# A change to a kernel

A Trainium2 kernel in Tile. Each change is traced through the code before it is run; then its result is given, and at the end why.

## The inputs

From the reference program:

~~~python
kernel_name = 'mk_gnn_resnorm_d2_gnn_r8_10e588'
~~~

The reference program's inputs, by name, type and shape:

~~~text
x: float32 [2500, 256]
src: int32 [82500]
dst: int32 [82500]
edge_type_8: int32 [82500]
edge_weight1: float32 [82500, 1]
L0_gnn_basis: float32 [2, 8, 256, 256]
L0_gnn_coeff: float32 [2, 8, 8]
L0_gnn_bias: float32 [2, 256]
L1_gnn_W_in: float32 [256, 256]
L1_gnn_b_in: float32 [256]
L1_gnn_W_agg: float32 [3, 256, 256]
L1_gnn_W_self: float32 [3, 256, 256]
L1_gnn_b_hid: float32 [3, 256]
L1_gnn_W_out: float32 [256, 256]
L1_gnn_b_out: float32 [256]
~~~

## The kernel

This version passes the check below. Lines that stand in the diff are not repeated here, as marked.

~~~python
import math
from contextlib import ExitStack
import numpy as np
import concourse.bass as bass
import concourse.tile as tile
from concourse import mybir
from concourse._compat import with_exitstack
F32 = mybir.dt.float32
F16 = mybir.dt.float16
I32 = mybir.dt.int32
AF = mybir.ActivationFunctionType
OP = mybir.AluOpType
AX = mybir.AxisListType
PSUM = bass.MemoryType.PSUM
DRAM = bass.MemoryType.DRAM
P = 128
N = 2500
E = 82500
D = 256
R = 8
B = 8
EPS = 1e-5
# ... lines 23 to 59 stand in the diff
    mv = pool.tile([P, nc.vector.BN_AGGR_DIM], F32, name="mv")
    nc.vector.bn_aggr(mv[:n], st[:n])
    sd = pool.tile([P, 1], F32, name="sd")
    nc.scalar.activation(sd[:n], mv[:n, 1:2], AF.Sqrt, bias=eps[:n])
    nc.vector.reciprocal(sd[:n], sd[:n])
    nc.vector.tensor_scalar(y[:n], y[:n], mv[:n, 0:1], sd[:n], op0=OP.subtract, op1=OP.mult)
def general(ctx, tc, x, srcT, dstT, etT, nrmT, wr_d, bias, w_in, b_in, w_agg, w_self, b_hid,
            w_out, b_out, out, x_d, h_d, x1_d):
    nc = tc.nc
    one = ctx.enter_context(tc.tile_pool(name="g_one", bufs=1))
    two = ctx.enter_context(tc.tile_pool(name="g_two", bufs=2))
    ps_s = ctx.enter_context(tc.tile_pool(name="g_ps_s", bufs=1, space=PSUM))
    ps_o = ctx.enter_context(tc.tile_pool(name="g_ps_o", bufs=1, space=PSUM))
    H = NT // 2
    iota = one.tile([P, H * P], F32, name="g_iota")
    nc.gpsimd.iota(iota, pattern=[[1, H * P]], base=0, channel_multiplier=0,
                   allow_small_or_imprecise_dtypes=True)
    iop = one.tile([P, 1], F32, name="g_iop")
    nc.gpsimd.iota(iop, pattern=[[0, 1]], base=0, channel_multiplier=1,
                   allow_small_or_imprecise_dtypes=True)
    ident = one.tile([P, P], F32, name="g_ident")
    nc.vector.tensor_scalar(ident, iota[:, :P], iop, None, op0=OP.is_equal)
    eps = one.tile([P, 1], F32, name="g_eps")
    nc.vector.memset(eps, EPS)
    zero = one.tile([P, 2 * D], F32, name="g_zero")
    nc.vector.memset(zero, 0.0)
    ones = one.tile([P, D], F32, name="g_ones")
    nc.vector.memset(ones, 1.0)
    src = one.tile([P, NCH], I32, name="g_src")
    nc.sync.dma_start(src, srcT)
    rel = one.tile([P, NCH], I32, name="g_rel")
    nc.sync.dma_start(rel, etT)
    dst_i = one.tile([P, NCH], I32, name="g_dsti")
    nc.sync.dma_start(dst_i, dstT)
    nrm = one.tile([P, NCH], F32, name="g_nrm")
    nc.sync.dma_start(nrm, nrmT)
    dst = one.tile([P, NCH], F32, name="g_dst")
    nc.vector.tensor_copy(dst, dst_i)
    dst_i = one.tile([P, NCH], I32, name="g_srcr")
    nc.vector.tensor_scalar(dst_i, src, float(R), None, op0=OP.mult)
    nc.vector.tensor_add(rel, dst_i, rel)
    W0 = one.tile([P, 2, 2, R, D], F32, name="g_W0")
    for l in range(2):
        for h in range(2):
            nc.sync.dma_start(W0[:, l, h], wr_d[l, :, h * P:(h + 1) * P].rearrange("r p o -> p r o"))
    mats = [w_in] + [w[l] for l in range(3) for w in (w_agg, w_self)] + [w_out]
    W1 = one.tile([P, len(mats), 2, D], F32, name="g_W1")
    for k, m in enumerate(mats):
        nc.sync.dma_start(W1[:, k], m.rearrange("(h p) o -> p h o", p=P))
    rows = [bias[0], bias[1], b_in, b_hid[0], b_hid[1], b_hid[2], b_out]
    bb = one.tile([P, len(rows), D], F32, name="g_bb")
    for k, m in enumerate(rows):
        nc.sync.dma_start(bb[:, k], bcast_rows(m, D))
    deg = one.tile([P, NT], F32, name="g_deg")
    def transposed(y, n):
        pt = ps_o.tile([P, 2, P], F32, name="g_pt")
        for f in range(2):
            nc.tensor.transpose(pt[:, f, :n], y[:n, f * P:(f + 1) * P], ident[:n, :n])
        yT = two.tile([P, 2, P], F32, name="g_yT")
        nc.vector.tensor_copy(yT[:, :, :n], pt[:, :, :n])
        return yT
    def segment_sum(table, ix, weights, finish):
        for half in range(2):
            acc = ps_s.tile([P, H // 2, 2 * D], F32, name="g_acc")
            for k in range(H // 2):
                nc.tensor.matmul(acc[:, k], zero[:, :P], zero, start=True, stop=False, skip_group_check=True)
            def chunk(c, n):
                m = two.tile([P, 3], F32, name="g_m")
                nc.vector.tensor_scalar(m[:n, 0:1], dst[:n, c], -float(half * H * P), None, op0=OP.add)
                if weights:
                    nc.vector.tensor_copy(m[:n, 1:2], nrm[:n, c])
                else:
                    nc.vector.memset(m[:n, 1:2], 1.0)
                v = ones
                if table is not None:
                    o = two.tile([P, 1], I32, name="g_o")
                    nc.vector.tensor_copy(o[:n], ix[:n, c])
                    v = two.tile([P, D], F32, name="g_v")
                    nc.gpsimd.indirect_dma_start(
                        out=v[:n], out_offset=None, in_=table,
                        in_offset=bass.IndirectOffsetOnAxis(ap=o[:n, 0:1], axis=0))
                S = two.tile([P, H, P], F32, name="g_S")
                nc.vector.tensor_scalar(S[:n].rearrange("p a b -> p (a b)"), iota[:n], m[:n, 0:1], m[:n, 1:2],
                                        op0=OP.is_equal, op1=OP.mult)
                for k in range(H):
                    nc.tensor.matmul(acc[:, k // 2, (k % 2) * D:(k % 2 + 1) * D], S[:n, k], v[:n],
                                     start=False, stop=False, skip_group_check=True)
            with tc.For_i(0, NCH - 1, 1) as i:
                chunk(bass.ds(i, 1), P)
            chunk(slice(NCH - 1, NCH), LAST)
            for k in range(H):
                finish(half * H + k, acc[:, k // 2, (k % 2) * D:(k % 2 + 1) * D])
    def project(h):
        for t in range(NT):
            n = rows_of(t)
            y = two.tile([P, D], F32, name="g_y")
            nc.sync.dma_start(y[:n], h[t * P:t * P + n])
            yT = transposed(y, n)
            xr = two.tile([P, R, D], F32, name="g_xr")
            for r in range(0, R, 2):
                po = ps_o.tile([P, 2, D], F32, name="g_po")
                for q in range(2):
                    for f in range(2):
                        nc.tensor.matmul(po[:n, q], yT[:, f, :n], W0[:, layer, f, r + q], start=(f == 0), stop=(f == 1))
                nc.scalar.copy(xr[:n, r:r + 2], po[:n])
            nc.sync.dma_start(x_d[t * P:t * P + n], xr[:n])
    def product(ins, n, b):
        po = ps_o.tile([P, D], F32, name="g_pm")
        for k, (yT, m) in enumerate(ins):
            for f in range(2):
                nc.tensor.matmul(po[:n], yT[:, f, :n], W1[:, m, f], start=(k + f == 0),
                                 stop=(k == len(ins) - 1 and f == 1))
        z = two.tile([P, D], F32, name="g_z")
        nc.vector.tensor_add(z[:n], po[:n], bb[:n, b])
        return z
    def end_rel(t, acc):
        n = rows_of(t)
        y = two.tile([P, D], F32, name="g_y")
        nc.vector.tensor_add(y[:n], acc[:n], bb[:n, layer])
        if layer == 0:
            nc.scalar.activation(y[:n], y[:n], AF.Relu)
            nc.sync.dma_start(h_d[0][t * P:t * P + n], y[:n])
            return
        xt = two.tile([P, D], F32, name="g_xt")
        nc.sync.dma_start(xt[:n], x[t * P:t * P + n])
        nc.vector.tensor_add(y[:n], y[:n], xt[:n])
        layernorm(nc, two, y, n, eps)
        nc.sync.dma_start(x1_d[t * P:t * P + n], y[:n])
        z = product([(transposed(y, n), 0)], n, 2)
        nc.sync.dma_start(h_d[1][t * P:t * P + n], z[:n])
    for layer in range(2):
        project(h_d[0] if layer else x)
        segment_sum(x_d.rearrange("n r o -> (n r) o"), rel, True, end_rel)
    def end_degree(t, acc):
        nc.vector.tensor_scalar(deg[:, t:t + 1], acc[:, 0:1], 1.0, None, op0=OP.max)
    segment_sum(None, None, False, end_degree)
    nc.vector.reciprocal(deg, deg)
    def end_mean(t, acc):
        n = rows_of(t)
        y = two.tile([P, D], F32, name="g_y")
        nc.vector.tensor_scalar(y[:n], acc[:n], deg[:n, t:t + 1], None, op0=OP.mult)
        aT = transposed(y, n)
        xt = two.tile([P, D], F32, name="g_xt")
        nc.sync.dma_start(xt[:n], h_d[(layer + 1) % 2][t * P:t * P + n])
        hT = transposed(xt, n)
        z = product([(aT, 1 + 2 * layer), (hT, 2 + 2 * layer)], n, 3 + layer)
        nc.scalar.activation(z[:n], z[:n], AF.Relu)
        if layer < 2:
            nc.sync.dma_start(h_d[layer % 2][t * P:t * P + n], z[:n])
            return
        q = product([(transposed(z, n), 7)], n, 6)
        xt = two.tile([P, D], F32, name="g_xt")
        nc.sync.dma_start(xt[:n], x1_d[t * P:t * P + n])
        nc.vector.tensor_add(q[:n], q[:n], xt[:n])
        layernorm(nc, two, q, n, eps)
        nc.sync.dma_start(out[t * P:t * P + n], q[:n])
# ... lines 216 to 259 stand in the diff
    import concourse.bacc as _bacc
    import concourse.tile as _tile
    from concourse import mybir as _mybir
    from concourse.bass_utils import run_bass_kernel_spmd as _run
    nc = _bacc.Bacc("TRN2", target_bir_lowering=False, num_devices=1)
    arrays, args = {}, []
    def give(name, a):
        a = np.ascontiguousarray(a)
        arrays[f"in_{name}_dram"] = a
        args.append(nc.dram_tensor(f"in_{name}_dram", a.shape, _mybir.dt.from_np(a.dtype), kind="ExternalInput").ap())
    def columns(name, fill):
        a = np.asarray(inputs[name]).reshape(E)
        if fill:
            a = np.concatenate([a, np.repeat(a[-1:], NCH * P - E)])
        else:
            a = np.pad(a, (0, NCH * P - E))
        return a.reshape(NCH, P)
    give("x", inputs["x"])
    dst = columns("dst", True)
    give("src", columns("src", False).T)
# ... lines 280 to 291 stand in the diff
    with _tile.TileContext(nc) as tc:
        gnn_kernel(tc, *args, o)
    r = _run(nc, [arrays], core_ids=[0])
    return r.results[0]["out_0_dram"]
~~~

## The check

Each version is built for the chip and then run in the instruction-level simulator with its race detector on. The run must end, and the outputs must be finite and agree with the reference within bounds. A version can fail by a data race, a semaphore race, a deadlock, NaN or inf, wrong values, a read of memory that it has not written, or a refusal by the build. The simulator fills memory that was never written with NaN and refuses most reads of bytes that still belong to an earlier tile. Tile gives a tile its slot at its first write; tiles of one tag take their slots in the order in which the code first writes them, while other ready work may be reordered; a deadlock over slots is found when the kernel is built.

## Change 1, to the kernel above

~~~diff
--- before.py
+++ after.py
@@ -23,37 +23,62 @@
 NCH = -(-E // P)
 LAST = E - (NCH - 1) * P
 NT = -(-N // P)
-WD = 7
-GC = 18
-NG = -(-NCH // GC)
-AB = 25
-NAB = N // AB
-SUB = 4
-MARGIN = 4.8
+TRI = [(0, 7), (2, 12), (5, 16)]
+QUI = [(0, 7), (2, 12), (5, 16), (9, 20), (12, 25)]
+TW, QW = 16, 25
+NTRI, NQUI = NCH // 3, NCH // 5
+assert NTRI * 3 == NCH and NQUI * 5 == NCH
+GT = 8
+NG = -(-NTRI // GT)
+NPAD = N + 28
 DB = 512
 NDB = -(-N // DB)
+SC = 32.0
+SW = 256.0
+MARGIN = 4.8
+GA = 15
+SA = 8
+GAP = 24
+LAGA = 26
+PARTS = [(0, 6), (6, 12), (12, 16)]
+BATCH = [(250, 17), (450, 15), (578, 6)]
 def rows_of(t):
     return min(P, N - t * P)
-def windows():
+def group_tiles():
     mean = E / N
+    def dev(e):
+        t = e / E
+        return MARGIN * math.sqrt((E - N) * t * (1 - t)) + 40
     lo, hi = [], []
-    for c in range(NCH):
-        e0, e1 = c * P, min(c * P + P, E) - 1
-        def dev(e):
-            t = e / E
-            return MARGIN * math.sqrt((E - N) * t * (1 - t)) + 40
-        lo.append(max(0, math.floor((e0 - dev(e0)) / mean) - 1))
-        hi.append(min(N, math.ceil((e1 + dev(e1)) / mean) + 2))
+    for g in range(NG):
+        e0, e1 = g * GT * 3 * P, min((g + 1) * GT * 3 * P, E) - 1
+        lo.append(max(0, math.floor((e0 - dev(e0)) / mean) - 1) // P)
+        hi.append((min(N, math.ceil((e1 + dev(e1)) / mean) + 2) - 1) // P)
     return lo, hi
-LO, HI = windows()
-WMAX = max(h - l for l, h in zip(LO, HI))
+TLO, THI = group_tiles()
+NB = len(TRI) + len(QUI) + 1
 def shape_constants():
-    crow = np.array([LO, [h - l for l, h in zip(LO, HI)]], np.float32)
+    g = np.arange(NCH) // (GT * 3)
+    crow = np.stack([np.array(TLO)[g] * P, np.array(THI)[g] * P])
     p = np.arange(P)
-    ccol = np.concatenate([(p % WD)[:, None], (p[:, None] % 16 == np.arange(16)[None, :])], 1)
-    return crow, ccol.astype(np.float32)
+    ccol = np.concatenate([(p % TW)[:, None], (p[:, None] % 16 == np.arange(16)[None, :])], 1)
+    cmax = np.array([b for _, b in TRI] + [b for _, b in QUI] + [P])
+    cmin = np.array([a for a, _ in TRI] + [a for a, _ in QUI] + [0])
+    return crow.astype(np.float32), ccol.astype(np.float32), np.concatenate([cmin, cmax]).astype(np.float32)
 def bcast_rows(ap, n):
     return bass.AP(tensor=ap.tensor, offset=ap.offset, ap=[[0, P], [1, n]])
+class Steps:
+    def __init__(self):
+        self.work = {}
+        self.now = -1
+    def at(self, step, fn, *args):
+        assert step > self.now
+        self.work.setdefault(step, []).append((fn, args))
+    def run_until(self, step):
+        while self.now < step:
+            self.now += 1
+            for fn, args in self.work.pop(self.now, ()):
+                fn(*args)
 def layernorm(nc, pool, y, n, eps):
     st = pool.tile([P, nc.vector.BN_STATS_DIM], F32, name="st")
     nc.vector.bn_stats(st[:n], y[:n])
@@ -216,44 +241,597 @@
     for layer in range(3):
         segment_sum(h_d[(layer + 1) % 2], src, False, end_mean)
 @with_exitstack
-def gnn_kernel(ctx, tc, x, srcT, dstT, etT, nrmT, dst0, dstk, crow, ccol,
+def gnn_kernel(ctx, tc, x, srcT, dstT, etT, nrmT, dst3, dst5, dst5q, dstk, crow, ccol, cbnd,
                basis, coeff, bias, w_in, b_in, w_agg, w_self, b_hid, w_out, b_out, out):
     nc = tc.nc
     ctx.enter_context(tc.manual_schedule())
     dram = ctx.enter_context(tc.tile_pool(name="dram", bufs=1, space=DRAM))
     wr_d = dram.tile([2, R, D, D], F32, name="wr_d")
-    h_d = [dram.tile([N, D], F32, name="h_d%d"%k) for k in range(2)]
+    h1_d = dram.tile([N, D], F32, name="h1_d")
     x1_d = dram.tile([N, D], F32, name="x1_d")
-    x_d = dram.tile([N, R, D], F32, name="x_d")
-    fl = ctx.enter_context(tc.tile_pool(name="fl", bufs=1))
-    flag = fl.tile([1, 1], I32, name="flag")
-    nc.vector.memset(flag, 1)
-    with tc.tile_pool(name="prep", bufs=1) as prep, tc.tile_pool(name="pp", bufs=2, space=PSUM) as pp:
-        ccs = prep.tile([P, 17], F32, name="ccs")
-        nc.sync.dma_start(ccs, ccol)
-        ps_t=pp
-        for l in range(2):
-            cf = prep.tile([P, R], F32, name="cf")
-            for b in range(B):
-                nc.sync.dma_start(cf[b * 16:(b + 1) * 16], bass.AP(
-                    tensor=coeff.tensor, offset=coeff.offset + l * R * B + b,
-                    ap=[[0, 16], [B, R]]))
-            mix = prep.tile([P, R, 16], F32, name="mix")
-            nc.vector.tensor_mul(mix, cf[:, :, None].to_broadcast([P, R, 16]),
-                                 ccs[:, None, 1:17].to_broadcast([P, R, 16]))
-            bs = prep.tile([P, 16, D], F32, name="bs")
-            nc.sync.dma_start(bs, basis[l].rearrange("b (i k) o -> (b i) k o", k=16))
-            wo = prep.tile([P, 16, D], F32, name="wo")
-            for k in range(8):
-                pw = ps_t.tile([P, 2, D], F32, name="pt")
-                nc.tensor.matmul(pw, mix.rearrange("p r i -> p (r i)"), bs[:, 2 * k:2 * k + 2], start=True, stop=True)
-                nc.scalar.copy(wo[:, 2 * k:2 * k + 2], pw)
-            nc.sync.dma_start(wr_d[l].rearrange("r (i k) o -> (r i) k o", k=16), wo)
-    v = nc.values_load(flag[0:1, 0:1], min_val=0, max_val=1)
+    h2_d = dram.tile([N, D], F32, name="h2_d")
+    xr_d = dram.tile([N, R, D], F32, name="xr_d")
+    part_d = dram.tile([NDB, 2, P, DB], F32, name="part_d")
+    ideg_d = dram.tile([1, N], F32, name="ideg_d")
+    fl = ctx.enter_context(tc.tile_pool(name="fl", bufs=1, side="right"))
+    NF = 2 * NT + 2 * NB + 1
+    ok = fl.tile([P, NF], F32, name="ok")
+    bad = fl.tile([P, 1], I32, name="bad")
+    with ExitStack() as fast:
+        fast_path(fast, tc, x, srcT, dstT, etT, nrmT, dst3, dst5, dst5q, dstk, crow, ccol, cbnd,
+                  basis, coeff, bias, w_in, b_in, w_agg, w_self, b_hid, w_out, b_out, out,
+                  wr_d, h1_d, x1_d, part_d, ideg_d, ok)
+    with tc.tile_pool(name="end", bufs=1) as end, tc.tile_pool(name="ps_end", bufs=1, space=PSUM) as ps_end:
+        one = end.tile([P, P], F32, name="one")
+        nc.vector.memset(one, 1.0)
+        s = end.tile([P, 1], F32, name="s")
+        nc.vector.reduce_sum(s, ok, axis=AX.X)
+        ps = ps_end.tile([P, 1], F32, name="ps")
+        nc.tensor.matmul(ps, one, s, start=True, stop=True)
+        nc.vector.tensor_scalar(bad, ps, float(2 * N + P * 2 * NB + NDB), None, op0=OP.not_equal)
+    v = nc.values_load(bad[0:1, 0:1], min_val=0, max_val=1)
     with tc.If(v > 0):
         with ExitStack() as gctx:
             general(gctx, tc, x, srcT, dstT, etT, nrmT, wr_d, bias, w_in, b_in, w_agg, w_self, b_hid,
-                    w_out, b_out, out, x_d, h_d, x1_d)
+                    w_out, b_out, out, xr_d, [h1_d, h2_d], x1_d)
+def fast_path(ctx, tc, x, srcT, dstT, etT, nrmT, dst3, dst5, dst5q, dstk, crow, ccol, cbnd,
+              basis, coeff, bias, w_in, b_in, w_agg, w_self, b_hid, w_out, b_out, out,
+              wr_d, h1_d, x1_d, part_d, ideg_d, ok):
+    nc = tc.nc
+    keep = ctx.enter_context(tc.tile_pool(name="keep", bufs=1, side="right"))
+    AT = keep.tile([P, NT, NPAD], F16, name="AT")
+    ATz = AT.rearrange("p a b -> p (a b)").bitcast(F32)
+    const = ctx.enter_context(tc.tile_pool(name="const", bufs=1))
+    idx = const.tile([P, NCH], I32, name="idx")
+    HEAD = 48
+    nc.sync.dma_start(idx[:, :HEAD], srcT[:, :HEAD])
+    ident = const.tile([P, P], F32, name="ident")
+    iota = const.tile([P, P], F32, name="iota")
+    nc.gpsimd.iota(iota, pattern=[[1, P]], base=0, channel_multiplier=0,
+                   allow_small_or_imprecise_dtypes=True)
+    iop = const.tile([P, 1], F32, name="iop")
+    nc.gpsimd.iota(iop, pattern=[[0, 1]], base=0, channel_multiplier=1,
+                   allow_small_or_imprecise_dtypes=True)
+    ccs = const.tile([P, 17], F32, name="ccs")
+    eps = const.tile([P, 1], F32, name="eps")
+    ones = const.tile([P, P], F16, name="ones")
+    l0 = ctx.enter_context(ExitStack())
+    edge = l0.enter_context(tc.tile_pool(name="edge", bufs=1))
+    gpool = l0.enter_context(tc.tile_pool(name="gpool", bufs=GA + 2))
+    spool = l0.enter_context(tc.tile_pool(name="spool", bufs=SA + 4))
+    apool = l0.enter_context(tc.tile_pool(name="apool", bufs=2))
+    rpool = l0.enter_context(tc.tile_pool(name="rpool", bufs=2))
+    ps_a = l0.enter_context(tc.tile_pool(name="ps_a", bufs=2, space=PSUM))
+    ps_t = l0.enter_context(tc.tile_pool(name="ps_t", bufs=1, space=PSUM))
+    ps_acc = l0.enter_context(tc.tile_pool(name="ps_acc", bufs=3, space=PSUM))
+    nrm = edge.tile([P, NCH], F32, name="nrm")
+    key = edge.tile([P, NCH], F32, name="key")
+    bk = edge.tile([P, NG], F32, name="bk")
+    bias_bc = edge.tile([P, 2, D], F32, name="bias_bc")
+    W = edge.tile([P, 2, R, D], F32, name="W")
+    l01 = ExitStack()
+    build = l01.enter_context(tc.tile_pool(name="build", bufs=1))
+    bwork = l01.enter_context(tc.tile_pool(name="bwork", bufs=8))
+    ps_b = l01.enter_context(tc.tile_pool(name="ps_b", bufs=2, space=PSUM))
+    iota16 = build.tile([P, NT * 13], F16, name="iota16")
+    nc.gpsimd.iota(iota16, pattern=[[1, NT * 13]], base=0, channel_multiplier=0,
+                   allow_small_or_imprecise_dtypes=True)
+    sl = build.tile([P, NCH], F32, name="sl")
+    keyA = build.tile([P, NCH], F32, name="keyA")
+    bq = build.tile([1, NQUI], I32, name="bq")
+    bmx = build.tile([P, NB], F32, name="bmx")
+    bmn = build.tile([P, NB], F32, name="bmn")
+    gathered = {}
+    def gather(layer, c, table):
+        n = P if c < NCH - 1 else LAST
+        g = gpool.tile([P, D], F32, name="g")
+        nc.gpsimd.indirect_dma_start(
+            out=g[:n], out_offset=None, in_=table,
+            in_offset=bass.IndirectOffsetOnAxis(ap=idx[:n, c:c + 1], axis=0))
+        gathered[layer, c] = g
+    for c in range(GA):
+        gather(0, c, x)
+    steps = Steps()
+    prep_ctx = ExitStack()
+    prep = prep_ctx.enter_context(tc.tile_pool(name="prep", bufs=1))
+    ti = prep.tile([P, NCH], I32, name="ti")
+    tj = prep.tile([P, NCH], I32, name="tj")
+    tb = prep.tile([P, NCH], I32, name="tb")
+    rel3 = prep.tile([P, NCH], F32, name="rel3")
+    def keys(c0, c1):
+        s = slice(c0, c1)
+        nc.sync.dma_start(ti[:, s], dstT[:, s])
+        nc.sync.dma_start(tb[:, s], bcast_rows(dst3[c0:c1], c1 - c0))
+        nc.sync.dma_start(tj[:, s], etT[:, s])
+        nc.sync.dma_start(nrm[:, s], nrmT[:, s])
+        if c0:
+            nc.sync.dma_start(idx[:, s], srcT[:, s])
+    def keys_1(c0, c1):
+        s = slice(c0, c1)
+        nc.vector.tensor_sub(rel3[:, s], ti[:, s], tb[:, s])
+        for j, (a, b) in enumerate(TRI):
+            s = slice(c0 + j, c1, 3)
+            nc.vector.tensor_scalar(key[:, s], tj[:, s], float(b - a), float(a), op0=OP.mult, op1=OP.subtract)
+        s = slice(c0, c1)
+        nc.vector.tensor_add(key[:, s], key[:, s], rel3[:, s])
+    keys(0, HEAD)
+    nc.sync.dma_start(ccs, ccol)
+    nc.vector.tensor_scalar(ident, iota, iop, None, op0=OP.is_equal)
+    keys_1(0, HEAD)
+    nc.vector.memset(eps, EPS)
+    nc.vector.memset(ones, 1.0)
+    nc.vector.memset(ok, 0.0)
+    cf = prep.tile([P, 2, R], F32, name="cf")
+    for l in range(2):
+        for b in range(B):
+            nc.scalar.dma_start(cf[b * 16:(b + 1) * 16, l], bass.AP(
+                tensor=coeff.tensor, offset=coeff.offset + l * R * B + b, ap=[[0, 16], [B, R]]))
+    mix = prep.tile([P, 2, R, 16], F32, name="mix")
+    nc.vector.tensor_mul(mix, cf[:, :, :, None].to_broadcast([P, 2, R, 16]),
+                         ccs[:, None, None, 1:17].to_broadcast([P, 2, R, 16]))
+    def w_load(l, q):
+        bs = prep.tile([P, 2, D], F32, name="bs", bufs=4)
+        nc.sync.dma_start(bs, basis[l].rearrange("b (i k) o -> (b i) k o", k=16)[:, 2 * q:2 * q + 2])
+        return bs
+    def w_mix(l, q, bs):
+        wo = prep.tile([P, 2, D], F32, name="wo", bufs=2)
+        pw = ps_t.tile([P, 2, D], F32, name="pt")
+        nc.tensor.matmul(pw, mix[:, l].rearrange("p r i -> p (r i)"), bs, start=True, stop=True)
+        nc.scalar.copy(wo, pw)
+        nc.scalar.dma_start(wr_d[l].rearrange("r (i k) o -> (r i) k o", k=16)[:, 2 * q:2 * q + 2], wo)
+    def load_w(l):
+        for h in range(2):
+            nc.sync.dma_start(W[:, h], wr_d[l, :, h * P:(h + 1) * P].rearrange("r p o -> p r o"))
+    bss = [w_load(0, q) for q in range(4)]
+    keys(HEAD, NCH)
+    for q in range(8):
+        w_mix(0, q, bss[q])
+        if q < 4:
+            bss.append(w_load(0, q + 4))
+    load_w(0)
+    tk = prep.tile([P, NG], I32, name="tk")
+    def keys_2():
+        keys_1(HEAD, NCH)
+    def keys_3():
+        nc.sync.dma_start(tk, dstk)
+        nc.sync.dma_start(tb, bcast_rows(dst5, NCH))
+        nc.sync.dma_start(bq, dst5q)
+        for l in range(2):
+            nc.sync.dma_start(bias_bc[:, l], bcast_rows(bias[l], D))
+        for j in range(3):
+            v = rel3[:, j:NCH:3]
+            nc.vector.tensor_reduce(bmx[:, j:j + 1], v, axis=AX.X, op=OP.max)
+            nc.vector.tensor_reduce(bmn[:, j:j + 1], v, axis=AX.X, op=OP.min)
+    def keys_4():
+        nc.vector.tensor_scalar(tj, idx, 127, None, op0=OP.bitwise_and)
+        nc.vector.tensor_copy(sl, tj)
+        nc.vector.tensor_scalar(tj, idx, 7, None, op0=OP.logical_shift_right)
+        nc.vector.tensor_sub(rel3, ti, tb)
+        for j, (a, b) in enumerate(QUI):
+            s = slice(j, NCH, 5)
+            nc.vector.tensor_scalar(keyA[:, s], tj[:, s], float(b - a), float(a), op0=OP.mult, op1=OP.subtract)
+        nc.vector.tensor_add(keyA, keyA, rel3)
+        nc.vector.tensor_copy(bk, tk)
+        nc.vector.tensor_scalar(bk, bk, ccs[:, 0:1], None, op0=OP.add)
+    def checks_1():
+        for j in range(5):
+            v = rel3[:, j:NCH:5]
+            nc.vector.tensor_reduce(bmx[:, 3 + j:4 + j], v, axis=AX.X, op=OP.max)
+            nc.vector.tensor_reduce(bmn[:, 3 + j:4 + j], v, axis=AX.X, op=OP.min)
+        for k in range(2):
+            nc.sync.dma_start((tj, tb)[k].bitcast(F32), bcast_rows(crow[k], NCH))
+    def checks_2():
+        nc.vector.tensor_sub(rel3, ti, tj.bitcast(F32))
+        nc.vector.tensor_reduce(bmn[:, 8:9], rel3, axis=AX.X, op=OP.min)
+        nc.vector.tensor_sub(rel3, ti, tb.bitcast(F32))
+        nc.vector.tensor_reduce(bmx[:, 8:9], rel3, axis=AX.X, op=OP.max)
+        bnd = prep.tile([P, 2 * NB], F32, name="bnd")
+        nc.sync.dma_start(bnd, bcast_rows(cbnd, 2 * NB))
+        nc.vector.tensor_tensor(ok[:, 2 * NT:2 * NT + NB], bmn, bnd[:, :NB], op=OP.is_ge)
+        nc.vector.tensor_tensor(ok[:, 2 * NT + NB:2 * NT + 2 * NB], bmx, bnd[:, NB:], op=OP.is_lt)
+    NZ = NT * NPAD // 2
+    ZA = 8
+    def zero(k):
+        n = NZ // ZA
+        (nc.vector.memset(ATz[:, k * n:(k + 1) * n], 0.0) if k % 3 == 2 else
+         nc.scalar.memzero(ATz[:, k * n:(k + 1) * n]))
+    for k in range(ZA):
+        steps.at(2 + 2 * k, zero, k)
+    steps.at(4, keys_2)
+    steps.at(8, keys_3)
+    steps.at(20, keys_4)
+    w2 = []
+    for q in range(8):
+        steps.at(50 + 2 * q, lambda q=q: w2.append(w_load(1, q)))
+        steps.at(56 + 2 * q, lambda q=q: w_mix(1, q, w2[q]))
+    steps.at(100, checks_1)
+    steps.at(110, checks_2)
+    steps.at(112, prep_ctx.close)
+    pbs, ohs_, ohd_ = {}, {}, {}
+    def count_hot(c):
+        n = P if c < NCH - 1 else LAST
+        a, b = QUI[c % 5]
+        w = b - a
+        ohs_[c] = ohs = bwork.tile([P, P], F16, name="ohs")
+        nc.vector.tensor_scalar(ohs[:n], iota16[:n, :P], sl[:n, c:c + 1], None, op0=OP.is_equal)
+        ohd_[c] = ohd = bwork.tile([P, NT * 13], F16, name="ohd")
+        nc.vector.tensor_scalar(ohd[:n, :NT * w], iota16[:n, :NT * w], keyA[:n, c:c + 1], None, op0=OP.is_equal)
+    def count_mm(c):
+        n = P if c < NCH - 1 else LAST
+        q, j = divmod(c, 5)
+        a, b = QUI[j]
+        if j == 0:
+            pbs[q] = ps_b.tile([P, NT, QW], F32, name="pb")
+        nc.tensor.matmul(pbs[q][:, :, a:b], ohs_.pop(c)[:n],
+                         ohd_.pop(c)[:n, :NT * (b - a)].rearrange("p (s d) -> p s d", s=NT),
+                         start=(j == 0), stop=(j == 4), skip_group_check=True)
+    def count_add(q):
+        v = nc.vector.value_load(bq[0:1, q:q + 1], min_val=0, max_val=N)
+        s = AT[:, :, bass.ds(v, QW)]
+        nc.vector.tensor_add(s, s, pbs.pop(q))
+    for c in range(NCH):
+        steps.at(c + LAGA, count_hot, c)
+        steps.at(c + LAGA + 3, count_mm, c)
+        if c % 5 == 4:
+            steps.at(c + LAGA + 5, count_add, c // 5)
+    tiles_of, first_group, last_group = [], {}, {}
+    for g in range(NG):
+        tiles_of.append(range(TLO[g], THI[g] + 1))
+        for t in tiles_of[-1]:
+            first_group.setdefault(t, g)
+            last_group[t] = g
+    def l0_layer(layer, s0, table, finalize):
+        acc, agg, S_, psA_ = {}, {}, {}, {}
+        def hot(c):
+            n = P if c < NCH - 1 else LAST
+            a, b = TRI[c % 3]
+            S_[c] = S = spool.tile([P, R * 11], F32, name="S")
+            nc.vector.tensor_scalar(S[:n, :R * (b - a)], iota[:n, :R * (b - a)], key[:n, c:c + 1],
+                                    nrm[:n, c:c + 1], op0=OP.is_equal, op1=OP.mult)
+        def scatter(c):
+            n = P if c < NCH - 1 else LAST
+            k, j = divmod(c, 3)
+            a, b = TRI[j]
+            g, bank, bt = k // GT, k // 2, k % 2
+            if k % GT == 0 and j == 0:
+                agg[g] = apool.tile([P, 2 * R, P], F32, name="agg")
+            if bt == 0 and j == 0:
+                psA_[bank] = ps_a.tile([P, 2, 2 * R, TW], F32, name="psA")
+            G, S = gathered.pop((layer, c)), S_.pop(c)
+            for h in range(2):
+                nc.tensor.matmul(psA_[bank][:, bt, h * R:(h + 1) * R, a:b], G[:n, h * P:(h + 1) * P],
+                                 S[:n, :R * (b - a)].rearrange("p (r d) -> p r d", r=R),
+                                 start=(bt == 0 and j == 0 and h == 0), stop=(j == 2), skip_group_check=True)
+            if j == 2 and (bt == 1 or k == NTRI - 1):
+                o = (k % GT - bt) * TW
+                nc.scalar.copy(agg[g][:, :, o:o + (bt + 1) * TW].rearrange("p i (t d) -> p t i d", d=TW),
+                               psA_.pop(bank)[:, :bt + 1])
+        def transform(g, part, m, st):
+            if part == 0:
+                st["pt"] = ps_t.tile([P, D], F32, name="pt")
+            for i in range(part * 4, part * 4 + 4):
+                nc.tensor.matmul(st["pt"][:m], agg[g][:, i, :m], W[:, i // R, i % R],
+                                 start=(i == 0), stop=(i == 2 * R - 1))
+            if part == 3:
+                agg.pop(g)
+        def select(g, m, st):
+            for t in tiles_of[g]:
+                st[t] = sel = rpool.tile([P, P], F32, name="sel", bufs=6)
+                nc.vector.tensor_scalar(sel[:m], iota[:m], bk[:m, g:g + 1], -float(P * t),
+                                        op0=OP.subtract, op1=OP.is_equal)
+        def rows(g, m, st):
+            st["rows"] = rpool.tile([P, D], F32, name="rows")
+            nc.scalar.copy(st["rows"][:m], st["pt"][:m])
+        def spread(g, m, st):
+            for t in tiles_of[g]:
+                if g == first_group[t]:
+                    acc[t] = ps_acc.tile([P, D], F32, name="acc")
+                nc.tensor.matmul(acc[t], st[t][:m], st["rows"][:m], start=(g == first_group[t]),
+                                 stop=(g == last_group[t]))
+        for c in range(NCH):
+            s = s0 + c
+            if c + GA < NCH:
+                steps.at(s, gather, layer, c + GA, table)
+            if c + SA < NCH:
+                steps.at(s, hot, c + SA)
+            steps.at(s, scatter, c)
+        end = 0
+        for g in range(NG):
+            m = min(GT, NTRI - g * GT) * TW
+            e = s0 + min((g + 1) * GT * 3, NCH) - 1
+            if g == 0 and layer == 0:
+                e += 8
+            st = {}
+            for part in range(4):
+                steps.at(e + 2 + part, transform, g, part, m, st)
+            steps.at(e + 4, select, g, m, st)
+            steps.at(e + 6, rows, g, m, st)
+            steps.at(e + 7, spread, g, m, st)
+            for t in tiles_of[g]:
+                if g == last_group[t]:
+                    end = max(end, finalize(e + 8, t, acc))
+        return hot, end
+    def finish_1(s, t, acc):
+        n = rows_of(t)
+        st = {}
+        def a():
+            st["h"] = h = rpool.tile([P, D], F32, name="hrow")
+            nc.vector.tensor_add(h[:n], acc.pop(t)[:n], bias_bc[:n, 0])
+        def b():
+            nc.scalar.activation(st["h"][:n], st["h"][:n], AF.Relu)
+            nc.sync.dma_start(h1_d[t * P:t * P + n], st["h"][:n])
+        steps.at(s, a)
+        steps.at(s + 1, b)
+        return s + 1
+    hot, end1 = l0_layer(0, 0, x, finish_1)
+    for c in range(SA):
+        hot(c)
+    S1 = NCH + GAP
+    assert end1 < S1 - 2
+    steps.run_until(end1)
+    hp = ctx.enter_context(tc.tile_pool(name="hp", bufs=1, side="right"))
+    hl = [hp.tile([P, NT, 2, D], F16, name="hl0"), None]
+    l02 = ExitStack()
+    env = {}
+    def open_2():
+        l01.close()
+        env["one"] = l02.enter_context(tc.tile_pool(name="l02a", bufs=1))
+        env["work"] = l02.enter_context(tc.tile_pool(name="work", bufs=2))
+        env["ps_m"] = l02.enter_context(tc.tile_pool(name="ps_m", bufs=1, space=PSUM))
+        env["ps_p"] = l02.enter_context(tc.tile_pool(name="ps_p", bufs=1, space=PSUM))
+        env["Win"] = Win = env["one"].tile([P, 2, D], F32, name="Win")
+        nc.sync.dma_start(Win, w_in.rearrange("(h p) o -> p h o", p=P))
+        env["bin"] = bin_bc = env["one"].tile([P, D], F32, name="bin_bc")
+        nc.sync.dma_start(bin_bc, bcast_rows(b_in, D))
+    def layernorm(pool, y, n, okc, low):
+        st = pool.tile([P, nc.vector.BN_STATS_DIM], F32, name="st")
+        nc.vector.bn_stats(st[:n], y[:n])
+        mv = pool.tile([P, nc.vector.BN_AGGR_DIM], F32, name="mv")
+        nc.vector.bn_aggr(mv[:n], st[:n])
+        sd = pool.tile([P, 1], F32, name="sd")
+        nc.scalar.activation(sd[:n], mv[:n, 1:2], AF.Sqrt, bias=eps[:n])
+        nc.vector.tensor_scalar(ok[:n, okc:okc + 1], mv[:n, 1:2], 2.0 ** -10 if low else 1e30, None,
+                                op0=OP.is_gt if low else OP.is_lt)
+        def rest():
+            nc.vector.reciprocal(sd[:n], sd[:n])
+            nc.vector.tensor_scalar(y[:n], y[:n], mv[:n, 0:1], sd[:n], op0=OP.subtract, op1=OP.mult)
+        return rest
+    def finish_2(s, t, acc):
+        n = rows_of(t)
+        d0 = t * P
+        st = {}
+        def fetch():
+            st["x"] = xt = env["work"].tile([P, D], F32, name="xt")
+            nc.sync.dma_start(xt[:n], x[d0:d0 + n])
+        def a():
+            work = env["work"]
+            st["y"] = y = work.tile([P, D], F32, name="y")
+            nc.vector.tensor_add(y[:n], acc.pop(t)[:n], bias_bc[:n, 1])
+            nc.vector.tensor_add(y[:n], y[:n], st["x"][:n])
+            st["ln"] = layernorm(work, y, n, t, True)
+        def b():
+            st["ln"]()
+            nc.sync.dma_start(x1_d[d0:d0 + n], st["y"][:n])
+        def c():
+            st["pT"] = pT = env["ps_m"].tile([P, 2, P], F32, name="pm")
+            for f in range(2):
+                nc.tensor.transpose(pT[:, f, :n], st["y"][:n, f * P:(f + 1) * P], ident[:n, :n])
+        def d():
+            st["xT"] = xT = env["work"].tile([P, 2, P], F32, name="xT")
+            nc.scalar.copy(xT[:, :, :n], st["pT"][:, :, :n])
+        def e():
+            st["ph"] = ph = env["ps_m"].tile([P, D], F32, name="pm")
+            for f in range(2):
+                nc.tensor.matmul(ph[:n], st["xT"][:, f, :n], env["Win"][:, f], start=(f == 0), stop=(f == 1))
+        def f():
+            st["h"] = h32 = env["work"].tile([P, D], F32, name="h32")
+            nc.vector.tensor_add(h32[:n], st["ph"][:n], env["bin"][:n])
+            nc.scalar.mul(hl[0][:n, t, 0], h32[:n], SC)
+        def g():
+            nc.vector.scalar_tensor_tensor(hl[0][:n, t, 1], st["h"][:n], SC, hl[0][:n, t, 0],
+                                           op0=OP.mult, op1=OP.subtract)
+        steps.at(s - 3, fetch)
+        for k, fn in enumerate((a, b, c, d, e, f, g)):
+            steps.at(s + k, fn)
+        return s + 6
+    def degree(j):
+        d0, w = j * DB, min(DB, N - j * DB)
+        st = {}
+        def mm(k):
+            if k == 0:
+                st["pd"] = env["ps_m"].tile([P, DB], F32, name="pm")
+            for s in range(4 * k, 4 * k + 4):
+                nc.tensor.matmul(st["pd"][:, :w], ones, AT[:, s, d0:d0 + w], start=(s == 0), stop=(s == NT - 1))
+        def fin():
+            dg = env["work"].tile([1, DB], F32, name="dg", bufs=1)
+            nc.vector.tensor_scalar(dg[:, :w], st["pd"][:1, :w], 1.0, None, op0=OP.max)
+            mx = env["work"].tile([1, 1], F32, name="mx")
+            nc.vector.tensor_reduce(mx, dg[:, :w], axis=AX.X, op=OP.max)
+            st["ok"] = okd = env["work"].tile([1, 1], F32, name="okd")
+            nc.vector.tensor_scalar(okd, mx, 2048.0, None, op0=OP.is_lt)
+            c = 2 * NT + 2 * NB
+            nc.vector.tensor_add(ok[:1, c:c + 1], ok[:1, c:c + 1], okd)
+            nc.vector.reciprocal(dg[:, :w], dg[:, :w])
+            nc.sync.dma_start(ideg_d[:, d0:d0 + w], dg[:, :w])
+        s0 = S1 + 60 + 26 * j
+        for k in range(5):
+            steps.at(s0 + k, mm, k)
+        steps.at(s0 + 6, fin)
+    def early(b, u):
+        j, h = divmod(u, 2)
+        d0, w = j * DB, min(DB, N - j * DB)
+        t0, t1 = PARTS[b]
+        st = {}
+        def mm(ts, first, last):
+            if first:
+                st["p"] = env["ps_p"].tile([P, DB], F32, name="pp")
+                if b:
+                    st["old"] = env["work"].tile([P, DB], F32, name="old")
+                    nc.sync.dma_start(st["old"][:, :w], part_d[j, h, :, :w])
+            for t in ts:
+                for q in range(2):
+                    nc.tensor.matmul(st["p"][:, :w], hl[0][:, t, q, h * P:(h + 1) * P], AT[:, t, d0:d0 + w],
+                                     start=(t == t0 and q == 0), stop=(t == t1 - 1 and q == 1))
+        def fin():
+            new = st["old"] if b else env["work"].tile([P, DB], F32, name="old")
+            if b:
+                nc.vector.tensor_add(new[:, :w], st["p"][:, :w], new[:, :w])
+            else:
+                nc.vector.tensor_copy(new[:, :w], st["p"][:, :w])
+            nc.sync.dma_start(part_d[j, h, :, :w], new[:, :w])
+        s, gap = BATCH[b]
+        s += S1 + u * gap
+        half = (t0 + t1) // 2
+        steps.at(s, mm, range(t0, half), True, False)
+        steps.at(s + 1, mm, range(half, t1), False, True)
+        steps.at(s + 3, fin)
+    steps.at(NCH + LAGA + 8, open_2)
+    for j in range(NDB):
+        degree(j)
+    for b in range(len(PARTS)):
+        for u in range(2 * NDB):
+            early(b, u)
+    load_w(1)
+    for c in range(GA):
+        gather(1, c, h1_d)
+    hot, end2 = l0_layer(1, S1, h1_d, finish_2)
+    for c in range(SA):
+        hot(c)
+    steps.run_until(max(end2, max(steps.work)))
+    l02.close()
+    l0.close()
+    lp = ctx.enter_context(tc.tile_pool(name="lp", bufs=1))
+    lw = ctx.enter_context(tc.tile_pool(name="lw", bufs=2))
+    ps_g = ctx.enter_context(tc.tile_pool(name="ps_g", bufs=2, space=PSUM))
+    ps_w = ctx.enter_context(tc.tile_pool(name="ps_w", bufs=1, space=PSUM))
+    ps_x = ctx.enter_context(tc.tile_pool(name="ps_x", bufs=2, space=PSUM))
+    hT = lp.tile([P, 2, 2, NT * P], F16, name="hT")
+    hl[1] = lp.tile([P, NT, 2, D], F16, name="hl1")
+    id16 = lp.tile([P, P], F16, name="id16")
+    nc.vector.tensor_copy(id16, ident)
+    Wm = lp.tile([P, 7, 2, 2, D], F16, name="Wm")
+    for k, m in enumerate([w_self[0], w_agg[0], w_self[1], w_agg[1], w_self[2], w_agg[2], w_out]):
+        wt = lw.tile([P, 2, D], F32, name="wt")
+        nc.sync.dma_start(wt, m.rearrange("(h p) o -> p h o", p=P))
+        nc.scalar.mul(Wm[:, k, 0], wt, SW)
+        nc.vector.scalar_tensor_tensor(Wm[:, k, 1], wt, SW, Wm[:, k, 0], op0=OP.mult, op1=OP.subtract)
+    bh = lp.tile([P, 3, 2], F32, name="bh")
+    with nc.allow_non_contiguous_dma(reason="bias vectors by partition"):
+        nc.sync.dma_start(bh, b_hid.rearrange("l (h p) -> p l h", p=P))
+    nc.vector.tensor_scalar(bh, bh, SC, None, op0=OP.mult)
+    bo_bc = lp.tile([P, D], F32, name="bo_bc")
+    nc.sync.dma_start(bo_bc, bcast_rows(b_out, D))
+    def block(j):
+        return j * DB, min(DB, N - j * DB)
+    def first_hT(t):
+        n = rows_of(t)
+        px = ps_x.tile([P, 2, 2, P], F16, name="px")
+        for q in range(2):
+            for f in range(2):
+                nc.tensor.transpose(px[:, q, f, :n], hl[0][:n, t, q, f * P:(f + 1) * P], id16[:n, :n])
+        (nc.scalar.copy if t % 2 else nc.vector.tensor_copy)(hT[:, :, :, t * P:t * P + n], px[:, :, :, :n])
+    def aggregate(l, j, pg, ss, s_first):
+        d0, w = block(j)
+        for s in ss:
+            k = rows_of(s)
+            for h in range(2):
+                for q in range(2):
+                    nc.tensor.matmul(pg[:, h, :w], hl[l % 2][:k, s, q, h * P:(h + 1) * P], AT[:k, s, d0:d0 + w],
+                                     start=(s == s_first and q == 0), stop=(s == NT - 1 and q == 1))
+    def fetch(l, j):
+        d0, w = block(j)
+        idg = lw.tile([P, DB], F32, name="idg")
+        nc.sync.dma_start(idg[:, :w], bcast_rows(ideg_d[0, d0:d0 + w], w))
+        olds = None
+        if l == 0:
+            olds = []
+            for h in range(2):
+                old = lw.tile([P, DB], F32, name="old")
+                nc.sync.dma_start(old[:, :w], part_d[j, h, :, :w])
+                olds.append(old)
+        return idg, olds
+    def mean(l, j, pg, fetched):
+        d0, w = block(j)
+        idg, olds = fetched
+        agh = lw.tile([P, 2, 2, DB], F16, name="agh", bufs=1)
+        for h in range(2):
+            ag = lw.tile([P, DB], F32, name="ag")
+            if olds:
+                nc.vector.tensor_add(ag[:, :w], pg[:, h, :w], olds[h][:, :w])
+                nc.vector.tensor_mul(ag[:, :w], ag[:, :w], idg[:, :w])
+            else:
+                nc.vector.tensor_mul(ag[:, :w], pg[:, h, :w], idg[:, :w])
+            nc.scalar.copy(agh[:, 0, h, :w], ag[:, :w])
+            nc.vector.tensor_sub(agh[:, 1, h, :w], ag[:, :w], agh[:, 0, h, :w])
+        return agh
+    def weigh(l, j, agh):
+        d0, w = block(j)
+        pw = ps_w.tile([P, 2, DB], F32, name="pw")
+        for o in range(2):
+            k = 0
+            for mat, mov in ((2 * l, hT[:, :, :, d0:d0 + w]), (2 * l + 1, agh[:, :, :, :w])):
+                for f in range(2):
+                    for a, b in ((0, 0), (0, 1), (1, 0)):
+                        nc.tensor.matmul(pw[:, o, :w], Wm[:, mat, a, f, o * P:(o + 1) * P], mov[:, b, f],
+                                         start=(k == 0), stop=(k == 11))
+                        k += 1
+        for o in range(2):
+            h32 = lw.tile([P, DB], F32, name="h32")
+            nc.scalar.activation(h32[:, :w], pw[:, o, :w], AF.Relu, bias=bh[:, l, o:o + 1], scale=1.0 / SW)
+            nc.scalar.copy(hT[:, 0, o, d0:d0 + w], h32[:, :w])
+            nc.vector.tensor_sub(hT[:, 1, o, d0:d0 + w], h32[:, :w], hT[:, 0, o, d0:d0 + w])
+    def turn(l, j):
+        d0, w = block(j)
+        for t in range(d0 // P, -(-(d0 + w) // P)):
+            n = rows_of(t)
+            if l < 2:
+                px = ps_x.tile([P, 2, 2, P], F16, name="px")
+                for q in range(2):
+                    for f in range(2):
+                        nc.tensor.transpose(px[:n, q, f], hT[:, q, f, t * P:t * P + n], id16)
+                (nc.scalar.copy if t % 2 else nc.vector.tensor_copy)(
+                    hl[(l + 1) % 2][:n, t], px[:n].rearrange("p q f n -> p q (f n)"))
+                continue
+            px = ps_x.tile([P, D], F32, name="px")
+            k = 0
+            for f in range(2):
+                for a, b in ((0, 0), (1, 0), (0, 1)):
+                    nc.tensor.matmul(px[:n], hT[:, a, f, t * P:t * P + n], Wm[:, 6, b, f],
+                                     start=(k == 0), stop=(k == 5))
+                    k += 1
+            xr = lw.tile([P, D], F32, name="xr")
+            nc.sync.dma_start(xr[:n], x1_d[t * P:t * P + n])
+            nc.vector.tensor_add(xr[:n], xr[:n], bo_bc[:n])
+            nc.vector.scalar_tensor_tensor(xr[:n], px[:n], 1.0 / (SC * SW), xr[:n], op0=OP.mult, op1=OP.add)
+            layernorm(lw, xr, n, NT + t, False)()
+            nc.sync.dma_start(out[t * P:t * P + n], xr[:n])
+    pgs, fet = {}, {}
+    s_early = PARTS[-1][1]
+    for t in range(NT):
+        first_hT(t)
+    todo = [(l, j) for l in range(3) for j in range(NDB)]
+    fet[todo[0]] = fetch(*todo[0])
+    ag_of = {}
+    for i, (l, j) in enumerate(todo):
+        if i + 1 < len(todo):
+            fet[todo[i + 1]] = fetch(*todo[i + 1])
+        first = s_early if l == 0 else 0
+        pg = ps_g.tile([P, 2, DB], F32, name="pg")
+        prev = todo[i - 1] if i else None
+        if l and j == 0:
+            aggregate(l, j, pg, range(0, 12), 0)
+            weigh(*prev, ag_of.pop(prev))
+            aggregate(l, j, pg, range(12, 16), 0)
+            turn(*prev)
+            aggregate(l, j, pg, range(16, NT), 0)
+        else:
+            aggregate(l, j, pg, range(first, NT), first)
+            if prev:
+                weigh(*prev, ag_of.pop(prev))
+                turn(*prev)
+        ag_of[l, j] = mean(l, j, pg, fet.pop((l, j)))
+    weigh(*todo[-1], ag_of.pop(todo[-1]))
+    turn(*todo[-1])
 _INS = ['L0_gnn_basis', 'L0_gnn_coeff', 'L0_gnn_bias', 'L1_gnn_W_in', 'L1_gnn_b_in', 'L1_gnn_W_agg',
         'L1_gnn_W_self', 'L1_gnn_b_hid', 'L1_gnn_W_out', 'L1_gnn_b_out']
 def kernel(**inputs):
@@ -280,12 +858,14 @@
     give("dst", dst.T)
     give("edge_type_8", columns("edge_type_8", False).T)
     give("edge_weight1", columns("edge_weight1", False).T)
-    give("dst0", dst[:, 0])
-    first = np.concatenate([dst[:, 0], np.repeat(dst[-1:, 0], NG * GC - NCH)])
-    give("dstk", np.repeat(first.reshape(NG, GC), WD, axis=1).T)
-    crow, ccol = shape_constants()
-    give("crow", crow)
-    give("ccol", ccol)
+    first = dst[:, 0]
+    give("dst3", np.repeat(first[::3], 3))
+    give("dst5", np.repeat(first[::5], 5))
+    give("dst5q", first[::5][None])
+    tri = np.concatenate([first[::3], np.repeat(first[-1:], NG * GT - NTRI)])
+    give("dstk", np.repeat(tri.reshape(NG, GT), TW, axis=1).T)
+    for name, a in zip(("crow", "ccol", "cbnd"), shape_constants()):
+        give(name, a)
     for name in _INS:
         give(name, inputs[name])
     o = nc.dram_tensor("out_0_dram", (N, D), F32, kind="ExternalOutput").ap()
~~~

### Trace

1. Inventory, in diff order.
 - Constants: windows of `WD` are replaced by `TRI`, `QUI`, `GT`, `BATCH`, `PARTS`; `group_tiles` and the class `Steps` are new, and `shape_constants` is rewritten.
 - `gnn_kernel`: new DRAM tiles; `ok` and `bad` on the right side; a fast path, then a sum of `ok`, then `general` under `tc.If`.
 - `fast_path`, layers 0 and 1: `AT`, rings `g`, `S`, `agg`, `rows`, `sel`; PSUM tags `psA`, `pt`, `acc`, `pb`, later `pm` and `pp`.
 - `fast_path`, the rest: `hT`, `hl1`, `Wm`; PSUM `pg`, `pw`, `px`.
 - Host: inputs `dst3`, `dst5`, `dst5q`, `dstk`, `crow`, `ccol`, `cbnd`.

2. Constants. E = 82500 gives NCH = 645, LAST = 68, NT = 20, NTRI = 215, NQUI = 129, NG = 27 and NDB = 5. Both asserts hold. `dstk` pads 215 to 216 and becomes [128, 27]. NF = 40 + 18 + 1 = 59. A full pass sums to 5000 + 2304 + 5, which is the constant that `bad` compares against.

3. Is there SBUF space? At the prep peak: `ok`/`bad` 288, `AT` 101120, const 4032, edge 23744, gpool 17408, spool 4224, apool 16384, rpool 7168, build 6400, bwork 6400, prep 23968. The total is 211136. The Trainium skill's SBUF page leaves 224 - 16 = about 208 KiB, so this fits. After `open_2`: 174368 + `hl0` 20480 + `Win`/`bin_bc` 3072 + work 14656 = 212576, which fits by about 250 bytes. The last phase totals about 209344.

4. Are there enough PSUM banks? First phase: 2 + 1 + 3 + 2 = 8. After `l01.close()`, the two `pb` banks become `pm` and `pp`, again 8. Last phase: `pg` 4, `pw` 2, `px` 2, again 8.

5. Does `start` clear a partial sum? In `psA`, only `bt == 0 and j == 0 and h == 0` starts. The Trainium skill's PSUM page says that this clears the bank's bits and that a later matmul overwrites where the bit is clear and adds where it is set. Ranges 0:7, 2:12, 5:16 cover all 16 columns. In `pb` the five ranges cover 0:25. The last bank holds k = 214 with `bt` = 0, and only `:bt + 1` is copied. The arithmetic is sound.

6. Are bytes written before their reads? The first 15 gathers read `idx[:, :48]`, which is loaded. `keys_2` at step 4 precedes `hot(48)` at step 40. `zero` ends at step 16, before the first `count_add` at 35. `keys_4` at 20 precedes `count_hot` at 26. The dynamic slice ends at 2500 + 25 = 2525, within NPAD = 2528. The last block is 2048 + 452 = 2500, so unwritten `hT` columns above 2500 are not read.

7. Rings of layer 0. `g` holds 16 of 17, `S` 9 of 12, and `pb` 2 of 2. The one `pt` slot: group 1 uses it at steps 49 to 53, `w_mix` at 56 to 70, and group 2 at 73 to 77. `agg[2]` starts at step 48 and `agg[0]` ends at 36. No two of these cross.

8. Close of `l01`. The last `count_add` is at 644 + 31 = 675 and `open_2` at 679. `end1` is 653 against S1 = 669. Tile 0 in layer 1 has last group 1, so its fetch is at S1 + 52 = 721, after `open_2`.

9. The one `pm` slot. Tiles 18 and 19 both end in group 26, since its low node is about 2410. Both `c` calls fall in one step: the transposes of tile 19 wait for the ACT copy of tile 18, one step later in the text. That copy is not behind the waiting transposes on PE, so each engine's queue can advance. `degree(0)` at S1 + 60 likewise waits for the DVE read in `f` in the same step. The engine-queue reading gives no cycle, though a strictly global text order would already stop there.

10. The one `pp` slot. `early` sets `s += S1 + u * gap`, the two matmul halves at s and s + 1, and `fin` at s + 3. Offsets from S1: batch 0 runs from 250 to 403 + 3. Batch 1 has u = 0 at 450, u = 5 at 525, u = 8 at 570 to 573, and u = 9 at 450 + 135 = 585. Batch 2 has u = 0 at 578 to 581, u = 1 at 584 to 587, u = 2 at 590. Batches 1 and 2 therefore overlap in time. Do two live tiles meet?

11. At 584, batch 2 u = 1 creates its `pp` and issues tiles 12 and 13 into it. At 585 two calls of `early` stand in `work[...]`. The loop `for b in range(len(PARTS))` registered batch 1 first, so `mm(..., True, False)` of batch 1 u = 9 runs first and first-writes a second `pp`. The call `mm(range(14, 16), False, True)` of batch 2 u = 1 comes after it. `ps_p` has `bufs=1`.

12. Following the waits: the new `pp` needs the older one released. That needs `fin` at 587, which reads the result of the matmuls on tiles 14 and 15. Those matmuls are on PE too, behind the one that waits. `ctx.enter_context(tc.manual_schedule())` covers the whole kernel. With the order kept as written on PE, this is a cycle on one engine, unlike step 9. If the scheduler may still pull the ready matmuls ahead, the cycle dissolves; nothing printed shows that mode doing so.

13. The remaining phase. The 2-byte transposes into `px` have even counts (128 or 68), so the pairing rule is met. `agh` with one slot is read by `weigh(*prev, ...)` before the next `mean` writes it. `pg` has two slots. `hl[1]` is read only after `turn` has written each of its tiles: range(0, 12), range(12, 16), then the rest.

14. Weighing. Space, banks, bits and initial writes close. The open point is the overlap at S1 + 585: two live `pp` tiles on a one-slot tag, with the older one's remaining matmuls behind the newer one's first on PE. Under the manual order this is met at build, before any value is computed. The forecast is a slot deadlock, with doubt only over how strictly the manual schedule holds the order.

Verdict before the run: it deadlocks (chance of passing: 40 in 100).

### Result

The version deadlocked.

~~~text
DeadlockException: Deadlock detected!
Tile pp_17712 (needed by I-17715, InstMatmult from kernel.py::673) is waiting for a slot of tag 'pp' (without tag= or offset=, a tile's tag is its name) of pool 'ps_p' (bufs=1); all of that tag's slots are held by pp_17694.
Tile g_17754 (needed by I-17757, InstDMACopy from kernel.py::328) is waiting for a slot of tag 'g' (without tag= or offset=, a tile's tag is its name) of pool 'gpool' (bufs=17); all of that tag's slots are held by g_17517, g_17532, g_17540, g_17550, g_17558, g_17566, g_17575, g_17585, g_17605, g_17621, g_17637, g_17653, g_17664, g_17676, g_17701, g_17725, g_17742.
If the tiles on a line above must be live at the same time, raise bufs= for their tag or give some of them another tag.
  line 872, in kernel: with _tile.TileContext(nc) as tc:
~~~

## Trying a fix

Steps 10 to 12 found it: `pp_17694` is batch 2's u = 1 tile, `pp_17712` batch 1's u = 9 tile, needed by matmul I-17715. Tile `g_17754` finds all 17 slots held because the scatters queue behind that matmul. Batch 2 must start after batch 1's `fin` at 588.

~~~diff
--- before.py
+++ after.py
@@ -42,5 +42,5 @@
 LAGA = 26
 PARTS = [(0, 6), (6, 12), (12, 16)]
-BATCH = [(250, 17), (450, 15), (578, 6)]
+BATCH = [(250, 17), (450, 15), (590, 6)]
 def rows_of(t):
     return min(P, N - t * P)
~~~

Batch 1 now ends at offset 588 and batch 2 runs from 590 to 644, with its last `fin` at 647, before the 658 of tiles 18 and 19. Each `pp` is read before the next is written, and no space total changes. Tiles 12 to 15 are ready earlier still. The risk is what the deadlock hid: the paired `pm` tiles of the last group, the last phase's rings, races and values. Chance of passing: 77 in 100.

The patched version passed the check.

The run confirms that starting batch 2 at 590 cures the slot deadlock, and the feared `pm`, race and value faults did not appear; it was not run on a chip. "must start after batch 1's `fin` at 588" is too strong: batch 1 is registered first, so a start at 588 itself puts that `fin` ahead. Given up is the overlap of the two batches. No other `BATCH` entry needs mending.

## Why change 1 failed

The deciding rule comes from the kept order of the build and its message: on a one-slot tag, no matmul of the older tile may stand behind the newer tile's first matmul on PE. Before the change there was no fast path with steps. The loop over `pw` in `gnn_kernel` gave each tile one matmul and its `nc.scalar.copy` before the next tile was written.

On a chip. The build stops while the instructions are being ordered, so no program exists and nothing reaches a chip.

The trace in hindsight. Steps 10 to 12 decided it, and they hold. The failing build settles the doubt in step 12: the ready matmuls of tiles 14 and 15 were not pulled ahead under `manual_schedule()`. Step 9's reading of `pm` is supported as well. At S1 + 60 `degree(0)` asks for the one `pm` slot in the text before the `f` of the same step that frees it, and the patched version passed with that order unchanged, so a strictly global text order is not the rule. The SBUF and PSUM totals of steps 3 and 4 do not depend on `BATCH`; the pass agrees with their conclusion that the pools fit, without proving each number.

To carry over. When several batches of work share a one-slot tag in a step-numbered schedule, compute the last start plus its finish of each batch against the first start of the next, and check the registration order within a shared step. Where an engine's order is kept, an overlap on a one-slot tag in which work that the older tile's release needs sits behind the newer tile's first write on the same engine is a slot deadlock.
